# A change to a kernel

A Trainium2 kernel in raw Bass. Each change is traced through the code before it is run; then its result is given, and at the end why.

## The inputs

From the reference program:

~~~python
kernel_name = 'mk_decoder_postln_d2_seqx_r8_daa6f8'
~~~

The reference program's inputs, by name, type and shape:

~~~text
x: float32 [64, 64, 128]
ctx_1024: float32 [64, 64, 128]
mask_BxS2_bk0: bool [64, 64]
L0_attn_Wq: float32 [128, 128]
L0_attn_bq: float32 [128]
L0_attn_Wk: float32 [128, 128]
L0_attn_bk: float32 [128]
L0_attn_Wv: float32 [128, 128]
L0_attn_bv: float32 [128]
L0_attn_Wo: float32 [128, 128]
L0_attn_bo: float32 [128]
L0_attn_rel_bias: float32 [16, 257]
L0_xattn_Wq: float32 [128, 128]
L0_xattn_Wk: float32 [128, 128]
L0_xattn_Wv: float32 [128, 128]
L0_xattn_Wo: float32 [128, 128]
L0_ffn_Ws1: float32 [128, 64]
L0_ffn_Ws2: float32 [64, 128]
L0_ffn_W1: float32 [8, 128, 64]
L0_ffn_W2: float32 [8, 64, 128]
L0_ffn_Wr: float32 [128, 8]
L1_attn_proj_mat: float32 [8, 128]
L1_attn_Wq: float32 [128, 128]
L1_attn_bq: float32 [128]
L1_attn_Wk: float32 [128, 128]
L1_attn_bk: float32 [128]
L1_attn_Wv: float32 [128, 128]
L1_attn_bv: float32 [128]
L1_attn_Wo: float32 [128, 128]
L1_attn_bo: float32 [128]
L1_xattn_g1: float32 [128]
L1_xattn_b1: float32 [128]
L1_xattn_g2: float32 [128]
L1_xattn_b2: float32 [128]
L1_xattn_Wq: float32 [128, 1024]
L1_xattn_Wkv: float32 [128, 2048]
L1_xattn_Wout: float32 [1024, 128]
L1_ffn_norm1_w: float32 [128]
L1_ffn_w1: float32 [512, 128]
L1_ffn_act_scale: float32 [1]
L1_ffn_act_bias: float32 [1]
L1_ffn_norm2_w: float32 [512]
L1_ffn_w2: float32 [128, 512]
~~~

## The kernel

This version passes the check below. Parts that the changes do not touch are left out, as marked.

~~~python
from contextlib import ExitStack
import numpy as np
import concourse.bass as bass
from concourse import mybir
F32 = mybir.dt.float32
BF16 = mybir.dt.bfloat16
I32 = mybir.dt.int32
ALU = mybir.AluOpType
ACT = mybir.ActivationFunctionType
AX = mybir.AxisListType
P = 128
S = 64
B = 64
H = 16
DH = 8
NT = B * S // P
T = 4
G = NT // T
GB = 2 * T
PAIRS = H // 2
# ... lines 21 to 31 left out
def columns(widths):
    at, where = 0, {}
    for name, width in widths.items():
        where[name] = (at, at + width)
        at += width
    return where, at
class Count:
    def __init__(self, i, per):
        self.i, self.per = i, per
    def __call__(self, n):
        assert 1 <= n <= self.per
        return self.i * self.per + n
class Chain:
    def __init__(self, eng, sem, i, per):
        self.eng, self.sem, self.at, self.n = eng, sem, Count(i, per), 0
    def __call__(self, ins):
        self.n += 1
        ins.then_inc(self.sem, 1)
        self.eng.wait_ge(self.sem, self.at(self.n))
class Norm:
    def __init__(self, sb):
        self.sums, self.stats, self.moments = sb("sums", [P, T, P]), sb("stats", [P, T, 6]), sb("mom", [P, T, 2])
def residual_step(nc, c, norm, step, tile, t, branch, x):
    step(nc.vector.tensor_tensor(norm.sums[:, t, :], branch, x, ALU.add))
# ... lines 56 to 63 stand in the diff
    nc.vector.tensor_scalar(c["stream"][:, bass.ds(i * T, T), :], norm.sums[:, :, :], 1.0, None, ALU.mult)
    for t in range(T):
        last = nc.vector.bn_aggr(norm.moments[:, t, :], norm.stats[:, t, :])
    step(last)
    return keep_moments(nc, c, norm, i)
def keep_moments(nc, c, norm, i):
    return nc.vector.tensor_scalar(c["moments"][:, bass.ds(i * T, T), :], norm.moments[:, :, :], 1.0, None, ALU.mult)
def attention_phase(nc, ctx, c, name, cross):
    sb = lambda n, shape, dt=F32: ctx.enter_context(nc.sbuf_tensor(f"{name}_{n}", shape, dt))
    sem = lambda n: c["sem"](f"{name}_{n}")
    w = c["w"]
    k = c["const"]
    stream, moments, rstd, ps = c["stream"], c["moments"], c["rstd"], c["psum"]
    pre = "c_" if cross else "a_"
    scale = float(DH) ** -0.5
    xs = sb("xs", [P, T, P])
    xT = sb("xT", [P, T * P])
    QT = sb("QT", [P, T * P])
    KT = sb("KT", [P, T * P])
    KX = sb("KX", [P, 2, 2, H, S])
    V2 = sb("V2", [P, GB, PAIRS, VW])
    prob = sb("prob", [P, 2, H, S])
    probT = sb("probT", [P, 2, PAIRS, P])
    top = sb("top", [P, 2, H])
    inv = sb("inv", [P, 2, H])
    ao = sb("ao", [P, 2, P])
    aoT = sb("aoT", [P, 2, P])
    norm = Norm(sb)
    if cross:
# ... lines 93 to 101 stand in the diff
            @block.sync
# ... lines 103 to 135 stand in the diff
                                                (cT if cross else xT)[:, b * S:(b + 1) * S], w(pre + "wv"), start=True, stop=True)
                last.then_inc(s["v_ps"], 1)
            def scores(g, t):
                tile = Count(g, T)
                pe.wait_ge(s["kx"], tile(t + 1))
                if t == 0:
                    pe.wait_ge(s["proj_sb"], Count(g, 2)(2))
                elif t == 1:
                    pe.wait_ge(s["v_sb"], Count(g, 1)(1))
                else:
                    pe.wait_ge(s["shifted"], tile(t - 1))
                for half in range(2):
                    for b in range(2):
                        last = nc.tensor.matmul(
                            ps[b * S:(b + 1) * S, 2 * (t % 2) + half, :], QT[:, t * P + b * S:t * P + (b + 1) * S],
                            KX[:, t % 2, b, half * 8:half * 8 + 8, :], start=True, stop=True)
                last.then_inc(s["scores"], 1)
            def turn_probs(g, t):
                pe.wait_ge(s["exped"], Count(g, T)(t + 1))
                if t >= 1:
                    pe.wait_ge(s["pT_sb"], Count(g, T)(t))
                for j in range(PAIRS):
                    last = nc.tensor.transpose(ps[:, 4 + j // 4, (j % 4) * P:(j % 4 + 1) * P],
                                               prob[:, t % 2, 2 * j:2 * j + 2, :], k("ident"))
                last.then_inc(s["pT_ps"], 1)
            def turn_out(g, t):
                pe.wait_ge(s["ao_ready"], Count(g, T)(t + 1))
                nc.tensor.transpose(ps[:, 6, 256:256 + P], ao[:, t % 2, :], k("ident")).then_inc(s["aoT_ps"], 1)
# ... lines 164 to 166 left out
                if t == T - 1:
                    last.then_inc(s["out_ps"], 1)
            def weigh(g, t):
                pe.wait_ge(s["pT_sb"], Count(g, T)(t + 1))
                for j in range(PAIRS):
                    for b in range(2):
                        last = nc.tensor.matmul(ps[b * S:(b + 1) * S, 6, j * VW:(j + 1) * VW],
                                                probT[:, t % 2, j, b * S:(b + 1) * S],
# ... lines 175 to 205 stand in the diff
                main(g, True)
# ... lines 207 to 224 stand in the diff
                                     scale=scale if cross else 1.0).then_inc(s["exped"], 1)
            def turned_probs(g, t):
                act.wait_ge(s["pT_ps"], Count(g, T)(t + 1))
                nc.scalar.copy(probT[:, t % 2, :, :], ps[:, 4:6, :].rearrange("p a (b q) -> p (a b) q", b=4)
                               ).then_inc(s["pT_sb"], 1)
            def turned_out(g, t):
# ... lines 231 to 251 stand in the diff
            main(G - 1, False)
        @block.vector
        def _(dve):
            def stage(g):
                for t in range(T):
                    tile = g * T + t
                    last = nc.vector.tensor_scalar(xs[:, t, :], stream[:, bass.ds(tile, 1), :],
# ... lines 259 to 264 stand in the diff
                else:
# ... lines 266 to 275 stand in the diff
                dve.wait_ge(s["v_ps"], Count(g, 1)(1))
                for q in range(2):
                    for par in range(2):
                        src = ps[par * S:(par + 1) * S, 2 + q, :].rearrange("p (b j e d) -> p b j e d", b=4, e=2, d=DH)[:, :, :, par, :]
                        dst = V2[par * S:(par + 1) * S, 4 * q:4 * q + 4, :, par * DH:(par + 1) * DH]
                        if cross:
                            last = nc.vector.tensor_copy(dst, src)
                        else:
                            bv = w("a_bv")[par * S:(par + 1) * S, :].rearrange("p (j e d) -> p j e d", e=2, d=DH)[:, :, par, :]
                            last = nc.vector.tensor_tensor(dst, src, bv.unsqueeze(1).to_broadcast([S, 4, PAIRS, DH]), ALU.add)
                last.then_inc(s["v_sb"], 1)
            def soften(g, t):
                step = Chain(dve, s["softening"], g * T + t, SOFTENING)
                dve.wait_ge(s["scores"], Count(g, T)(t + 1))
                if t >= 2:
                    dve.wait_ge(s["pT_ps"], Count(g, T)(t - 1))
                sc = ps[:, 2 * (t % 2):2 * (t % 2) + 2, :].rearrange("p a (h q) -> p (a h) q", q=S)
                if not cross:
                    step(nc.vector.tensor_tensor(prob[:, t % 2, :, :], sc, c["relbias"][:, :, :], ALU.add))
                    sc = prob[:, t % 2, :, :]
                step(nc.vector.tensor_reduce(top[:, t % 2, :], sc, AX.X, ALU.max))
                nc.vector.tensor_tensor(prob[:, t % 2, :, :], sc, top[:, t % 2, :].unsqueeze(2).to_broadcast([P, H, S]),
                                        ALU.subtract).then_inc(s["shifted"], 1)
            def divide(g, t):
                dve.wait_ge(s["pv_ps"], Count(g, T)(t + 1))
                pv = ps[:, 6, 0:PAIRS * VW].rearrange("p (j v) -> p j v", v=VW)
                nc.vector.reciprocal(inv[:, t % 2, :].rearrange("p (j e) -> p j e", e=2), pv[:, :, 2 * DH:VW]
                                     ).then_inc(s["inverse"], 1)
                dve.wait_ge(s["inverse"], Count(g, T)(t + 1))
                nc.vector.tensor_tensor(
                    ao[:, t % 2, :].rearrange("p (j e d) -> p j e d", e=2, d=DH),
                    pv[:, :, 0:2 * DH].rearrange("p j (e d) -> p j e d", e=2),
# ... lines 308 to 334 stand in the diff
            soften(0, 0)
            with dve.Fori(0, G - 1) as g:
                main(g, True)
            main(G - 1, False)
# ... lines 339 to 349 stand in the diff
                nc.gpsimd.tensor_tensor(
# ... lines 351 to 364 stand in the diff
def stage_tiles(nc, c, xs, i):
    for t in range(T):
        tile = i * T + t
        last = nc.vector.tensor_scalar(xs[:, t, :], c["stream"][:, bass.ds(tile, 1), :], c["moments"][:, bass.ds(tile, 1), 0],
                                       c["rstd"][:, bass.ds(tile, 1)], ALU.subtract, ALU.mult)
    return last
def experts_phase(nc, ctx, c, name):
    sb = lambda n, shape, dt=F32: ctx.enter_context(nc.sbuf_tensor(f"{name}_{n}", shape, dt))
    s = {n: c["sem"](f"{name}_{n}") for n in (
        "staged xT_ps xT_sb logits_ps pad_zero gap expgap prob up pick relu_done gated hidden down_ps down_sb y_ps "
        "steps tile_done turn_done").split()}
    w, ps = c["w"], c["psum"]
    E, F = 8, 64
    C = E * F // P
    xs, xT, norm = sb("xs", [P, T, P]), sb("xT", [P, T * P]), Norm(sb)
# ... lines 380 to 383 left out
    STEPS = 5 + 2 * T
    with nc.Block() as block:
        @block.tensor
        def _(pe):
            pe.wait_ge(s["pad_zero"], 1)
            with pe.Fori(0, G) as i:
                one, up, down = Count(i, 1), Count(i, C + 1), Count(i, C)
                pe.wait_ge(s["staged"], one(1))
                for t in range(T):
                    last = nc.tensor.transpose(ps[:, 0, t * P:(t + 1) * P], xs[:, t, :], c["const"]("ident"))
                last.then_inc(s["xT_ps"], 1)
                pe.wait_ge(s["xT_sb"], one(1))
# ... lines 396 to 429 left out
                last.then_inc(s["y_ps"], 1)
                pe.wait_ge(s["turn_done"], one(1))
        @block.scalar
        def _(act):
            with act.Fori(0, G) as i:
                one, up, down = Count(i, 1), Count(i, C + 1), Count(i, C)
                act.wait_ge(s["xT_ps"], one(1))
                nc.scalar.copy(xT[:, :], ps[:, 0, :]).then_inc(s["xT_sb"], 1)
# ... lines 438 to 458 left out
                nc.scalar.copy(yT[:, :], ps[:, 6, :]).then_inc(s["down_sb"], 1)
                act.wait_ge(s["turn_done"], one(1))
        @block.vector
        def _(dve):
            nc.vector.memset(hid[:, C, :], 0.0).then_inc(s["pad_zero"], 1)
            with dve.Fori(0, G) as i:
                one, up, down = Count(i, 1), Count(i, C + 1), Count(i, C)
                step = Chain(dve, s["steps"], i, STEPS)
                stage_tiles(nc, c, xs, i).then_inc(s["staged"], 1)
# ... lines 468 to 486 left out
                for t in range(T):
                    if t == 0:
                        dve.wait_ge(s["y_ps"], one(1))
                    residual_step(nc, c, norm, step, i * T + t, t, ps[:, 7, t * P:(t + 1) * P], xs[:, t, :]).then_inc(s["tile_done"], 1)
                dve.wait_ge(s["tile_done"], Count(i, T)(T))
                assert step.n == STEPS, step.n
                keep_moments(nc, c, norm, i).then_inc(s["turn_done"], 1)
                dve.wait_ge(s["turn_done"], one(1))
def fourier_phase(nc, ctx, c, name):
    sb = lambda n, shape, dt=F32: ctx.enter_context(nc.sbuf_tensor(f"{name}_{n}", shape, dt))
    s = {n: c["sem"](f"{name}_{n}") for n in (
        "consts v_zero staged xT_ps xT_sb qkv_ps qk_sb v_sb z_ps reduced wrapped feats kv_ps kv_sb kvT_ps kvT_sb o_ps o_sb "
        "y_ps yT_sb yt_ps steps tile_done turn_done").split()}
    w, ps = c["w"], c["psum"]
# ... lines 501 to 507 left out
    xs, xT, norm = sb("xs", [P, T, P]), sb("xT", [P, T * P]), Norm(sb)
# ... lines 509 to 520 left out
    STEPS = UPG + 2 * T
    with nc.Block() as block:
        @block.tensor
        def _(pe):
            pe.wait_ge(s["consts"], 6)
            with pe.Fori(0, G) as i:
# ... lines 527 to 605 left out
                for par in range(2):
                    for q in range(Q4):
                        if par == 0:
                            pe.wait_ge(s["o_sb"], quarter(q + 1))
                        at = (par * Q4 + q) * P
# ... lines 611 to 613 left out
                last.then_inc(s["y_ps"], 1)
                pe.wait_ge(s["yT_sb"], one(1))
                for t in range(T):
                    last = nc.tensor.transpose(ps[:, 7, t * P:(t + 1) * P], yT[:, t * P:(t + 1) * P], c["const"]("ident"))
                last.then_inc(s["yt_ps"], 1)
                pe.wait_ge(s["turn_done"], one(1))
        @block.scalar
        def _(act):
# ... lines 622 to 625 left out
            with act.Fori(0, G) as i:
                one, per_tile, unit, quarter = Count(i, 1), Count(i, T), Count(i, UPG), Count(i, Q4)
                act.wait_ge(s["xT_ps"], one(1))
                nc.scalar.copy(xT[:, :], ps[:, 6, :]).then_inc(s["xT_sb"], 1)
                act.wait_ge(s["qkv_ps"], one(1))
                nc.scalar.activation(qT[:, :], ps[:, 4, :], ACT.Identity, bias=qb[:, :], scale=turn_scale)
                nc.scalar.activation(kT[:, :], ps[:, 5, :], ACT.Identity, bias=kb[:, :], scale=turn_scale).then_inc(s["qk_sb"], 1)
                def features(n):
# ... lines 634 to 650 left out
                    nc.scalar.activation(cos, view(wrap[:, n % 2, :]), ACT.Sin, bias=half_pi[:, :], scale=-TWO_PI).then_inc(s["feats"], 1)
                for n in range(UPG):
                    features(n)
                    v = n - T * KU
                    if n < T * KU:
                        if n % 2 == 0 and n >= 2:
# ... lines 657 to 660 left out
                            nc.scalar.copy(kvs[:, :, :, :], ps[:, 4:6, :].rearrange("p a (b e m) -> p (a b) e m", b=2, e=2)).then_inc(s["kv_sb"], 1)
                    elif v == 0:
                        act.wait_ge(s["kv_ps"], per_tile(T))
                        act.wait_ge(s["kvT_ps"], per_tile(T - 1))
                        nc.scalar.copy(kvs[:, :, :, :], ps[:, 4:6, :].rearrange("p a (b e m) -> p (a b) e m", b=2, e=2)).then_inc(s["kv_sb"], 1)
                act.wait_ge(s["y_ps"], one(1))
                nc.scalar.activation(yT[:, :].rearrange("p (t b s) -> p b t s", b=2, s=S),
                                     ps[:, 6, :].rearrange("p (b t s) -> p b t s", b=2, s=S), ACT.Identity,
                                     bias=w("f_bo")).then_inc(s["yT_sb"], 1)
                act.wait_ge(s["turn_done"], one(1))
        @block.vector
        def _(dve):
# ... lines 673 to 675 left out
            with dve.Fori(0, G) as i:
                one, per_tile, unit, quarter = Count(i, 1), Count(i, T), Count(i, UPG), Count(i, Q4)
                step = Chain(dve, s["steps"], i, STEPS)
                stage_tiles(nc, c, xs, i).then_inc(s["staged"], 1)
# ... lines 680 to 685 left out
                last.then_inc(s["v_sb"], 1)
# ... lines 687 to 714 left out
                for t in range(T):
                    if t == 0:
                        dve.wait_ge(s["yt_ps"], one(1))
                    residual_step(nc, c, norm, step, i * T + t, t, ps[:, 7, t * P:(t + 1) * P], xs[:, t, :]).then_inc(s["tile_done"], 1)
                dve.wait_ge(s["tile_done"], per_tile(T))
                assert step.n == STEPS, step.n
                keep_moments(nc, c, norm, i).then_inc(s["turn_done"], 1)
                dve.wait_ge(s["turn_done"], one(1))
        @block.gpsimd
        def _(pool):
            nc.gpsimd.tensor_tensor(projX[:, :, :], w("f_proj").unsqueeze(1).to_broadcast([P, H, M]),
                                    c["const"]("headmask").unsqueeze(2).to_broadcast([P, H, M]), ALU.mult).then_inc(s["consts"], 1)
def latents_phase(nc, ctx, c, name):
# ... lines 728 to 734 stand in the diff
    momc = sb("momc", [P, NT, 2])
    rstd2, rstdc = sb("rstd2", [P, NT]), sb("rstdc", [P, NT])
    keep, drop, bias = sb("keep", [P, NT]), sb("drop", [P, NT]), sb("bias", [P, B])
    A, N = sb("A", [P, H, P]), sb("N", [P, H, P])
    ident, ident16 = c["const"]("ident"), c["ident16"]
    ones16, ones32 = sb("ones16", [P, P], BF16), sb("ones32", [P, P])
    with ExitStack() as early:
        load = lambda n, shape, dt=F32: early.enter_context(nc.sbuf_tensor(f"{name}_{n}", shape, dt))
        mats = load("mats", [P, 4, PAIRS, P])
        cs = load("cs", [P, NT, P])
        mask = load("mask", [P, NT + B], mybir.dt.uint8)
        stats, momt = load("stats2", [P, T, 6]), load("momt", [P, T, 2])
        with nc.Block() as block:
            @block.sync
            def _(sp):
                sp.dma_start(mats[:, :, :, :], c["l_mats"]).then_inc(s["mats_in"], 16)
                sp.dma_start(mask[:, :], c["mask"]).then_inc(s["mats_in"], 16)
                sp.dma_start(cs[:, :, :], c["ctx"]).then_inc(s["ctx_in"], 16)
            @block.tensor
            def _(pe):
                pe.wait_ge(s["mats_in"], 32)
                for h in range(H):
# ... lines 757 to 760 left out
                    at = (h % 8 // 2) * P
                    nc.tensor.matmul(ps[:, par, at:at + P], mats[r, 0, h // 2, :], mats[r, 1, h // 2, :], start=True, stop=True)
# ... lines 763 to 766 left out
            def _(act):
                for q in range(2):
                    act.wait_ge(s["ab_ps"], q + 1)
                    for par in range(2):
                        heads = slice(8 * q + par, 8 * q + 8, 2)
                        nc.scalar.activation(A[:, heads, :], ps[:, par, :].rearrange("p (h d) -> p h d", d=P), ACT.Copy,
                                             scale=0.125).then_inc(s["ab_sb"], 1)
                        nc.scalar.copy(N[:, heads, :], ps[:, 2 + par, :].rearrange("p (h d) -> p h d", d=P)).then_inc(s["ab_sb"], 1)
# ... lines 775 to 778 left out
            def _(dve):
# ... lines 780 to 790 left out
                dve.wait_ge(s["ctx_in"], 16)
                with dve.Fori(0, G) as i:
                    step = Chain(dve, s["prep_steps"], i, 2)
# ... lines 794 to 796 left out
                    dve.sem_inc(s["taken"], 1)
# ... lines 798 to 800 left out
                    nc.vector.tensor_scalar(momc[:, bass.ds(i * T, T), :], momt[:, :, :], 1.0, None, ALU.mult).then_inc(s["prep"], 1)
                dve.wait_ge(s["prep"], G + 2)
                nc.vector.tensor_scalar(rstdc[:, :], momc[:, :, 1], LN_EPS, None, ALU.add).then_inc(s["stats2"], 1)
# ... lines 804 to 809 left out
    craw, xs = sb("craw", [P, T, P]), sb("xs", [P, T, P])
    gx = sb("gx", [P, 2, T, P])
    XT, XT16 = sb("XT", [P, GB, 2, S]), sb("XT16", [P, GB, 2 * S], BF16)
    X = sb("X", [P, GB, P])
    th, th16 = sb("th", [P, GB, H, S]), sb("th16", [P, GB, H, S], BF16)
    top, diag = sb("top", [P, 4, PAIRS]), sb("diag", [P, 3, PAIRS, P], BF16)
    prob = sb("prob", [P, 4, 2, 512])
    recip = sb("recip", [P, 2, 512])
    share = sb("share", [P, 2, 2, 2, 512])
# ... lines 819 to 823 left out
    with nc.Block() as block:
        @block.sync
        def _(sp):
            sp.dma_start(craw[:, :, :], c["ctx"][:, 0:T, :]).then_inc(s["ctx_in"], 16)
            with sp.Fori(1, G) as i:
                sp.wait_ge(s["scaled"], i)
                sp.dma_start(craw[:, :, :], c["ctx"][:, bass.ds(i * T, T), :]).then_inc(s["ctx_in"], 16)
        @block.tensor
        def _(pe):
            def heads(g, gathered):
                one, head = Count(g, 1), Count(g, H)
                pe.wait_ge(s["staged"], one(1))
# ... lines 836 to 841 left out
                for h in range(H):
                    if h in BETWEEN and gathered is not None:
                        gather(gathered, BETWEEN[h])
                    if h >= 4:
                        pe.wait_ge(s["th_sb"], head(h - 3))
                    nc.tensor.matmul(ps[:, h % 4, :], A[:, h, :], XT[:, :, 1, :], start=True, stop=True).then_inc(s["th_ps"], 1)
            def keys_back(g):
                for b in range(GB):
                    last = nc.tensor.transpose(ps[:, 4 + b // 4, (b % 4) * P:(b % 4 + 1) * P], XT[:, b, :, :], ident)
                last.then_inc(s["X_ps"], 1)
            def rough(g, b):
                if b == 0:
                    pe.wait_ge(s["th16"], Count(g, H)(H))
                    pe.wait_ge(s["XT16"], Count(g, 1)(1))
                else:
                    pe.wait_ge(s["top"], Count(g, GB)(b))
                for j in range(PAIRS):
                    last = nc.tensor.matmul(ps[:, j // 4, (j % 4) * P:(j % 4 + 1) * P], th16[:, b, 2 * j:2 * j + 2, :],
                                            XT16[:, b, :], start=True, stop=True)
                last.then_inc(s["rough"], 1)
            def scores(g, b):
                batch = Count(g, GB)
                if b >= 1:
                    pe.wait_ge(s["exped"], batch(b))
                for q in range(2):
                    nc.tensor.matmul(ps[:, 2 + q, :], XT[:, b, :, :], th[:, b, 8 * q:8 * q + 8, :], start=True, stop=False)
                pe.wait_ge(s["diag"], batch(b + 1))
                for q in range(2):
                    last = nc.tensor.matmul(ps[:, 2 + q, :], ones16[:, :], diag[:, b % 3, 4 * q:4 * q + 4, :], start=False, stop=True)
                last.then_inc(s["scores"], 1)
            def sums(g, p):
                pe.wait_ge(s["exped"], Count(g, GB)(2 * p + 2))
# ... lines 874 to 880 stand in the diff
                        last = nc.tensor.matmul(ps[at:at + 32, 6 + p % 2, :], ones32[:, 0:32], prob[:, (2 * p + b) % 4, q, :],
                                                start=True, stop=True)
                last.then_inc(s["sums"], 1)
            def gather(g, b):
                if b == 0:
                    pe.wait_ge(s["X_sb"], Count(g, 1)(1))
                else:
                    pe.wait_ge(s["px_sb"], Count(g, GB)(b))
                for q in range(2):
                    last = nc.tensor.matmul(ps[:, 4 + q, :], X[:, b, :], prob[:, b % 4, q, :], start=True, stop=True)
                last.then_inc(s["px_ps"], 1)
            def start(g):
                keys_back(g)
                rough(g, 0)
                rough(g, 1)
            def main(g):
                for b in range(GB):
                    scores(g, b)
                    if b + 2 < GB:
                        rough(g, b + 2)
                    if b % 2 == 1:
                        sums(g, b // 2)
                    if b >= LAG:
                        gather(g, b - LAG)
            def combine(g):
                pe.wait_ge(s["px_sb"], Count(g, GB)(GB))
                for h in range(H):
                    last = nc.tensor.matmul(ps[:, 6, :], N[:, h, :], px[:, h, :, :], start=(h == 0), stop=(h == H - 1))
                last.then_inc(s["y_ps"], 1)
            def finish(g):
                pe.wait_ge(s["yT_sb"], Count(g, 1)(1))
                for t in range(T):
                    last = nc.tensor.transpose(ps[:, 7, t * P:(t + 1) * P], yT[:, t * P:(t + 1) * P], ident)
                last.then_inc(s["yt_ps"], 1)
# ... lines 915 to 928 left out
        def _(act):
            def heads(g):
# ... lines 931 to 933 left out
                nc.scalar.copy(XT[:, :, 0, :], ps[:, 1, :].rearrange("p (b s) -> p b s", s=S)).then_inc(s["XT_sb"], 1)
                for h in range(H):
                    act.wait_ge(s["th_ps"], head(h + 1))
                    nc.scalar.copy(th[:, :, h, :], ps[:, h % 4, :].rearrange("p (b s) -> p b s", s=S)).then_inc(s["th_sb"], 1)
                    if h == 0:
                        act.wait_ge(s["XT_sb"], one(1))
                        nc.scalar.copy(XT16[:, :, :], XT[:, :, :, :].rearrange("p b a s -> p b (a s)")).then_inc(s["XT16"], 1)
            def main(g):
                batch = Count(g, GB)
                for b in range(GB):
                    act.wait_ge(s["scores"], batch(b + 1))
                    if b >= 4:
                        act.wait_ge(s["px_ps"], batch(b - 3))
                    nc.scalar.activation(prob[:, b % 4, :, :], ps[:, 2:4, :], ACT.Exp,
                                         bias=bias_now[:, b:b + 1]).then_inc(s["exped"], 1)
            def finish(g):
                act.wait_ge(s["y_ps"], Count(g, 1)(1))
                nc.scalar.copy(yT[:, :], ps[:, 6, :]).then_inc(s["yT_sb"], 1)
# ... lines 952 to 959 left out
        def _(dve):
            def prepare(g, after):
                if after is not None:
                    dve.wait_ge(s["latT_ps"], after)
                dve.wait_ge(s["ctx_in"], 16 * g + 32)
                for t in range(T):
                    tile = g * T + t
                    nc.vector.tensor_scalar(lat[:, t, :], c["stream"][:, bass.ds(tile, 1), :], c["moments"][:, bass.ds(tile, 1), 0],
                                            rstd2[:, bass.ds(tile, 1)], ALU.subtract, ALU.mult)
                    nc.vector.tensor_scalar(xs[:, t, :], c["stream"][:, bass.ds(tile, 1), :], c["moments"][:, bass.ds(tile, 1), 0],
                                            c["rstd"][:, bass.ds(tile, 1)], ALU.subtract, ALU.mult)
# ... lines 971 to 976 left out
                nc.vector.tensor_scalar(c["stream"][:, bass.ds(g * T, T), :], xs[:, :, :], 1.0, None, ALU.mult)
            def heads(g, gathered):
                head = Count(g, H)
                for h in range(H):
                    if h in BETWEEN and gathered is not None:
                        divide(gathered, BETWEEN[h])
                    dve.wait_ge(s["th_sb"], head(h + 1))
                    nc.vector.tensor_copy(th16[:, :, h, :], th[:, :, h, :]).then_inc(s["th16"], 1)
            def divide(g, b):
                batch = Count(g, GB)
                dve.wait_ge(s["px_ps"], batch(b + 1))
                dve.wait_ge(s["share"], Count(g, 2 * GB)(2 * b + 2))
                nc.vector.tensor_tensor(px[:, :, b, :], ps[:, 4:6, :].rearrange("p a (h s) -> p (a h) s", s=S),
                                        share[:, (b // 2) % 2, b % 2, :, :].rearrange("p a (h s) -> p (a h) s", s=S),
                                        ALU.mult).then_inc(s["px_sb"], 1)
            def row_tops(g, b):
                dve.wait_ge(s["rough"], Count(g, GB)(b + 1))
                nc.vector.tensor_reduce(top[:, b % 4, :], ps[:, 0:2, :].rearrange("p a (j n) -> p (a j) n", n=P), AX.X, ALU.max,
                                        negate=True).then_inc(s["top"], 1)
            def invert(g, p):
                dve.wait_ge(s["sums"], Count(g, BP)(p + 1))
                if p >= 2:
                    dve.wait_ge(s["share"], Count(g, 2 * GB)(4 * p - 4))
                nc.vector.reciprocal(recip[:, p % 2, :], ps[:, 6 + p % 2, :]).then_inc(s["recip"], 1)
# ... lines 1001 to 1005 left out
            def main(g, prepare_next):
                for b in range(GB):
                    if b + 2 < GB:
                        row_tops(g, b + 2)
                    if b % 2 == 1:
                        invert(g, b // 2)
                    if b >= LAG:
                        divide(g, b - LAG)
# ... lines 1014 to 1024 stand in the diff
            start(0)
            with dve.Fori(0, G - 1) as g:
                main(g, True)
                dve.wait_ge(s["exped"], Count(g, GB)(GB))
                nc.vector.tensor_scalar(bias_now[:, :], bias[:, bass.ds((g + 1) * GB, GB)], 1.0, None, ALU.mult)
                heads(g + 1, g)
                start(g + 1)
                finish(g)
# ... lines 1033 to 1037 left out
        def _(pool):
            wide = lambda a: a.unsqueeze(1).to_broadcast([P, T, P])
            group = lambda a, g: a[:, bass.ds(g * T, T)].unsqueeze(2).to_broadcast([P, T, P])
            def prepare(g, part):
# ... lines 1042 to 1044 left out
                elif part == 1:
                    nc.gpsimd.tensor_tensor(gx[:, 1, :, :], cx[:, :, :], wide(w("l_g1")), ALU.mult).then_inc(s["prep0"], 1)
                elif part == 2:
                    pool.wait_ge(s["prep0"], Count(g, 1)(1))
                    nc.gpsimd.tensor_tensor(lat[:, :, :], gx[:, 0, :, :], wide(w("l_b2")), ALU.add)
                elif part == 3:
                    nc.gpsimd.tensor_tensor(cx[:, :, :], gx[:, 1, :, :], wide(w("l_b1")), ALU.add).then_inc(s["prep1"], 1)
                elif part == 4:
                    pool.wait_ge(s["prep1"], Count(g, 1)(1))
                    nc.gpsimd.tensor_tensor(gx[:, 0, :, :], cx[:, :, :], group(keep, g), ALU.mult)
                elif part == 5:
                    nc.gpsimd.tensor_tensor(gx[:, 1, :, :], lat[:, :, :], group(drop, g), ALU.mult).then_inc(s["prep2"], 1)
                elif part == 6:
                    pool.wait_ge(s["prep2"], Count(g, 1)(1))
                    nc.gpsimd.tensor_tensor(cx[:, :, :], gx[:, 0, :, :], gx[:, 1, :, :], ALU.add).then_inc(s["staged"], 1)
            def shift(g, b):
                pool.wait_ge(s["top"], Count(g, GB)(b + 1))
                if b >= 3:
                    pool.wait_ge(s["scores"], Count(g, GB)(b - 2))
                nc.gpsimd.tensor_tensor(diag[:, b % 3, :, :], ident16[:, :].unsqueeze(1).to_broadcast([P, PAIRS, P]),
                                        top[:, b % 4, :].unsqueeze(2).to_broadcast([P, PAIRS, P]), ALU.mult).then_inc(s["diag"], 1)
            def spread(g, p):
                pool.wait_ge(s["recip"], Count(g, BP)(p + 1))
                if p >= 2:
                    pool.wait_ge(s["px_sb"], Count(g, GB)(2 * p - 2))
                pool.sem_inc(s["taken"], 1)
                for n in range(4):
                    nc.gpsimd.partition_broadcast(share[:, p % 2, n // 2, n % 2, :], recip[32 * n:32 * n + 1, p % 2, :], P
                                                  ).then_inc(s["share"], 1)
                    pool.wait_ge(s["share"], Count(g, 2 * GB)(4 * p + n + 1))
                    pool.sem_inc(s["taken"], 1)
# ... lines 1076 to 1093 left out
def bitlinear_phase(nc, ctx, c, name):
    sb = lambda n, shape, dt=F32: ctx.enter_context(nc.sbuf_tensor(f"{name}_{n}", shape, dt))
    s = {n: c["sem"](f"{name}_{n}") for n in (
        "mags mag_ps quant ws_ready staged ss1 root1 x_ready x_ps x_sb h_ps r_sb h_sb g_sb ss2 root2 q_ready q_ps q_sb y_ps "
        "tile_done turn_done steps wsteps taken out1").split()}
    w, ps = c["w"], c["psum"]
# ... lines 1100 to 1103 left out
    xs, norm = sb("xs", [P, T, P]), Norm(sb)
# ... lines 1105 to 1114 left out
    EARLY, STEPS = 4, 2 * (3 + 6) + 3 * T
# ... lines 1116 to 1125 left out
    with nc.Block() as block:
        def down(pe, per_tile, t):
# ... lines 1128 to 1131 left out
            if t == T - 1:
                last.then_inc(s["y_ps"], 1)
# ... lines 1134 to 1190 left out
        def _(dve):
# ... lines 1192 to 1206 left out
            with dve.Fori(0, G) as i:
                one, per_tile = Count(i, 1), Count(i, T)
                step = Chain(dve, s["steps"], i, STEPS)
                wide = lambda a, n: a.unsqueeze(2).to_broadcast([P, T, n])
                stage_tiles(nc, c, xs, i).then_inc(s["staged"], 1)
# ... lines 1212 to 1233 left out
    var_ready = c["sem"](f"{name}_var_ready")
    root_ready = c["sem"](f"{name}_root_ready")
# ... lines 1236 to 1247 left out
    normed = c["sem"]("normed")
    stored = c["sem"]("stored")
# ... lines 1250 to 1255 left out
                nc.vector.tensor_scalar(y[:, bass.ds(i, 1), :], c["stream"][:, bass.ds(i, 1), :], c["moments"][:, bass.ds(i, 1), 0],
                                        c["rstd"][:, bass.ds(i, 1)], ALU.subtract, ALU.mult).then_inc(normed, 1)
# ... lines 1258 to 1263 left out
def build(nc, ins, out, upto=6, start=0):
# ... lines 1265 to 1267 left out
    with ExitStack() as ctx:
        sb = lambda n, shape, dt=F32: ctx.enter_context(nc.sbuf_tensor(n, shape, dt))
        late, const = sb("late_weights", [P, n_w - n_early]), sb("const", [P, n_c])
        def weight(n):
            lo, hi = where_w[n]
            return early[:, lo:hi] if hi <= n_early else late[:, lo - n_early:hi - n_early]
        taken = []
        def semaphore(n):
            taken.append(nc.alloc_semaphore(name=n))
# ... lines 1277 to 1281 left out
        c = {
            "sem": semaphore,
            "w": weight, "const": lambda n: const[:, slice(*where_c[n])],
            "stream": sb("stream", [P, NT, P]), "moments": sb("moments", [P, NT, 2]), "rstd": sb("rstd", [P, NT]),
            "bq_scaled": sb("bq_scaled", [P, 1]), "ident16": sb("ident16", [P, P], BF16),
            "psum": ctx.enter_context(nc.psum_tensor("psum", [P, 8, 512], F32)),
# ... lines 1288 to 1385 left out
~~~

## The check

Each version is built for the chip and then run in the instruction-level simulator with its race detector on. The run must end, and the outputs must be finite and agree with the reference within bounds. A version can fail by a data race, a semaphore race, a deadlock, NaN or inf, wrong values, a read of memory that it has not written, or a refusal by the build. The simulator fills memory that was never written with NaN and refuses most reads of bytes that still belong to an earlier tile.

## Change 1, to the kernel above

~~~diff
--- before.py
+++ after.py
@@ -56,8 +56,9 @@
     step(nc.vector.bn_stats(norm.stats[:, t, :], norm.sums[:, t, :]))
     nc.vector.tensor_scalar(c["stream"][:, bass.ds(tile, 1), :], norm.sums[:, t, :], 1.0, None, ALU.mult)
     return nc.vector.bn_aggr(norm.moments[:, t, :], norm.stats[:, t, :])
-def residual_group(nc, c, norm, step, i, branch, x):
-    step(nc.vector.tensor_tensor(norm.sums[:, :, :], branch, x, ALU.add))
+def residual_group(nc, c, norm, step, i, branch, x, branch_read):
+    nc.vector.tensor_tensor(norm.sums[:, :, :], branch, x, ALU.add).then_inc(branch_read, 1)
+    step.eng.wait_ge(branch_read, step.at.i + 1)
     for t in range(T):
         last = nc.vector.bn_stats(norm.stats[:, t, :], norm.sums[:, t, :])
     step(last)
@@ -93,9 +94,16 @@
         cs = sb("cs", [P, T, P])
         cT = sb("cT", [P, T * P])
         ropes = sb("ropes", [P, 4, T * P])
-    names = ("staged xT_ps xT_sb proj_ps proj_sb v_ps v_sb kx scores softening shifted exped pT_ps pT_sb pv_ps inverse "
+    ahead_of = sb("ahead_of", [P, 4 if cross else 2, T * P])
+    if cross:
+        PIECES = [None, None, ("c_wq", xT), ("c_wk", cT), ("c_wqr", xT), ("c_wkr", cT)]
+        SLOT = {2: 0, 4: 1, 3: 2, 5: 3}
+    else:
+        PIECES = [None, ("a_wk", xT), ("a_wq", xT)]
+    PN = len(PIECES)
+    names = ("staged piece_ps piece_sb proj_sb v_ps v_sb kx scores softening shifted exped pT_ps pT_sb pv_ps inverse out_read "
              "ao_ready aoT_ps aoT_sb out_ps steps v_zero v_ones").split()
-    s = {n: sem(n) for n in names + ("ctx_in cT_sb cT_ps roped".split() if cross else [])}
+    s = {n: sem(n) for n in names + ("ctx_in roped".split() if cross else [])}
     SOFTENING = 1 if cross else 2
     with nc.Block() as block:
         if cross:
@@ -103,33 +111,25 @@
             def _(sp):
                 sp.dma_start(cs[:, :, :], c["ctx"][:, 0:T, :]).then_inc(s["ctx_in"], 16)
                 with sp.Fori(1, G) as i:
-                    sp.wait_ge(s["cT_ps"], i)
+                    sp.wait_ge(s["piece_ps"], Count(i - 1, PN)(2))
                     sp.dma_start(cs[:, :, :], c["ctx"][:, bass.ds(i * T, T), :]).then_inc(s["ctx_in"], 16)
         @block.tensor
         def _(pe):
-            def columns_of(g):
-                pe.wait_ge(s["staged"], Count(g, 1)(1))
-                for t in range(T):
-                    last = nc.tensor.transpose(ps[:, 0, t * P:(t + 1) * P], xs[:, t, :], k("ident"))
-                last.then_inc(s["xT_ps"], 1)
-                if cross:
-                    pe.wait_ge(s["ctx_in"], Count(g, 16)(16))
+            def piece(g, n):
+                if n == 0:
+                    pe.wait_ge(s["staged"], Count(g, 1)(1))
+                else:
+                    pe.wait_ge(s["piece_sb"], Count(g, PN)(n))
+                if PIECES[n] is None:
+                    if n == 1:
+                        pe.wait_ge(s["ctx_in"], Count(g, 16)(16))
                     for t in range(T):
-                        last = nc.tensor.transpose(ps[:, 1, t * P:(t + 1) * P], cs[:, t, :], k("ident"))
-                    last.then_inc(s["cT_ps"], 1)
-            def project_in(g):
-                pe.wait_ge(s["xT_sb"], Count(g, 1)(1))
-                if cross:
-                    pe.wait_ge(s["cT_sb"], Count(g, 1)(1))
-                    for bank, (weight, columns) in enumerate((("c_wq", xT), ("c_wqr", xT), ("c_wk", cT), ("c_wkr", cT))):
-                        last = nc.tensor.matmul(ps[:, bank, :], w(weight), columns[:, :], start=True, stop=True)
+                        last = nc.tensor.transpose(ps[:, 7, t * P:(t + 1) * P], (xs if n == 0 else cs)[:, t, :], k("ident"))
+                    last.then_inc(s["piece_ps"], 1)
                 else:
-                    nc.tensor.matmul(ps[:, 1, :], w("a_wq"), xT[:, :], start=True, stop=True)
-                    last = nc.tensor.matmul(ps[:, 0, :], w("a_wk"), xT[:, :], start=True, stop=True)
-                last.then_inc(s["proj_ps"], 1)
+                    weight, columns = PIECES[n]
+                    nc.tensor.matmul(ps[:, 7, :], w(weight), columns[:, :], start=True, stop=True).then_inc(s["piece_ps"], 1)
             def values(g):
-                if cross:
-                    pe.wait_ge(s["roped"], Count(g, 1)(1))
                 for b in range(GB):
                     for par in range(2):
                         last = nc.tensor.matmul(ps[par * S:(par + 1) * S, 2 + b // 4, (b % 4) * P:(b % 4 + 1) * P],
@@ -175,31 +175,35 @@
                                                 V2[:, 2 * t + b, j, :], start=True, stop=True)
                 last.then_inc(s["pv_ps"], 1)
             def main(g, ahead):
+                def ahead_piece(n):
+                    if ahead and n < PN:
+                        piece(g + 1, n)
                 for t in range(T):
                     if t + 1 < T:
                         scores(g, t + 1)
-                    if t == T - 1 and ahead:
+                    elif ahead:
                         pe.wait_ge(s["shifted"], Count(g, T)(T - 1))
-                        columns_of(g + 1)
+                        scores(g + 1, 0)
+                    ahead_piece(3 * t if t < 2 else PN)
                     turn_probs(g, t)
-                    if t == T - 1 and ahead:
-                        project_in(g + 1)
+                    ahead_piece(3 * t + 1 if t < 2 else PN)
                     if t >= 1:
                         turn_out(g, t - 1)
-                    if t == T - 1 and ahead and not cross:
-                        values(g + 1)
+                    ahead_piece(3 * t + 2 if t < 2 else PN)
+                    if t == 1 and ahead:
+                        pe.wait_ge(s["piece_sb"], Count(g + 1, PN)(PN))
                     if t >= 1:
                         project_out(g, t - 1)
                     weigh(g, t)
-                if ahead and cross:
+                if ahead:
                     values(g + 1)
                 turn_out(g, T - 1)
                 project_out(g, T - 1)
                 if ahead:
-                    scores(g + 1, 0)
+                    pe.wait_ge(s["out_read"], Count(g, 1)(1))
             pe.wait_ge(s["v_ones"], 1)
-            columns_of(0)
-            project_in(0)
+            for n in range(PN):
+                piece(0, n)
             values(0)
             scores(0, 0)
             with pe.Fori(0, G - 1) as g:
@@ -207,18 +211,25 @@
             main(G - 1, False)
         @block.scalar
         def _(act):
-            def columns_of(g):
-                act.wait_ge(s["xT_ps"], Count(g, 1)(1))
-                nc.scalar.copy(xT[:, :], ps[:, 0, :]).then_inc(s["xT_sb"], 1)
-                if cross:
-                    act.wait_ge(s["cT_ps"], Count(g, 1)(1))
-                    nc.scalar.copy(cT[:, :], ps[:, 1, :]).then_inc(s["cT_sb"], 1)
-            def project_in(g):
-                if not cross:
-                    act.wait_ge(s["proj_ps"], Count(g, 1)(1))
-                    nc.scalar.activation(KT[:, :], ps[:, 0, :], ACT.Identity, bias=w("a_bk")).then_inc(s["proj_sb"], 1)
-                    nc.scalar.activation(QT[:, :], ps[:, 1, :], ACT.Identity, bias=c["bq_scaled"][:, :],
-                                         scale=scale).then_inc(s["proj_sb"], 1)
+            def piece(g, n):
+                act.wait_ge(s["piece_ps"], Count(g, PN)(n + 1))
+                if PIECES[n] is None:
+                    nc.scalar.copy((xT if n == 0 else cT)[:, :], ps[:, 7, :]).then_inc(s["piece_sb"], 1)
+                elif cross:
+                    nc.scalar.copy(ahead_of[:, SLOT[n], :], ps[:, 7, :]).then_inc(s["piece_sb"], 1)
+                elif n == 1:
+                    nc.scalar.activation(ahead_of[:, 0, :], ps[:, 7, :], ACT.Identity, bias=w("a_bk")).then_inc(s["piece_sb"], 1)
+                else:
+                    nc.scalar.activation(ahead_of[:, 1, :], ps[:, 7, :], ACT.Identity, bias=c["bq_scaled"][:, :],
+                                         scale=scale).then_inc(s["piece_sb"], 1)
+            def take_over(g, first):
+                act.wait_ge(s["piece_sb"], Count(g, PN)(PN))
+                if not first:
+                    act.wait_ge(s["kx"], Count(g - 1, T)(T))
+                nc.scalar.copy(KT[:, :], ahead_of[:, 0, :]).then_inc(s["proj_sb"], 1)
+                if not first:
+                    act.wait_ge(s["scores"], Count(g - 1, T)(T))
+                nc.scalar.copy(QT[:, :], ahead_of[:, 1, :]).then_inc(s["proj_sb"], 1)
             def exponent(g, t):
                 act.wait_ge(s["shifted"], Count(g, T)(t + 1))
                 nc.scalar.activation(prob[:, t % 2, :, :], prob[:, t % 2, :, :], ACT.Exp,
@@ -231,21 +242,27 @@
                 act.wait_ge(s["aoT_ps"], Count(g, T)(t + 1))
                 nc.scalar.copy(aoT[:, t % 2, :], ps[:, 6, 256:256 + P]).then_inc(s["aoT_sb"], 1)
             def main(g, ahead):
-                for t in range(T):
-                    if t == T - 1 and ahead:
-                        columns_of(g + 1)
+                def ahead_piece(n):
+                    if ahead and n < PN:
+                        piece(g + 1, n)
+                for t in range(T):
+                    ahead_piece(3 * t if t < 2 else PN)
                     turned_probs(g, t)
-                    if t == T - 1 and ahead:
-                        project_in(g + 1)
+                    ahead_piece(3 * t + 1 if t < 2 else PN)
                     if t >= 1:
                         turned_out(g, t - 1)
                     if t + 1 < T:
                         exponent(g, t + 1)
-                turned_out(g, T - 1)
+                    ahead_piece(3 * t + 2 if t < 2 else PN)
+                    if t == T - 2 and ahead and not cross:
+                        take_over(g + 1, False)
                 if ahead:
                     exponent(g + 1, 0)
-            columns_of(0)
-            project_in(0)
+                turned_out(g, T - 1)
+            for n in range(PN):
+                piece(0, n)
+            if not cross:
+                take_over(0, True)
             exponent(0, 0)
             with act.Fori(0, G - 1) as g:
                 main(g, True)
@@ -259,6 +276,7 @@
                                                    moments[:, bass.ds(tile, 1), 0], rstd[:, bass.ds(tile, 1)],
                                                    ALU.subtract, ALU.mult)
                 last.then_inc(s["staged"], 1)
+            def keep_staged(g):
                 dve.wait_ge(s["staged"], Count(g, 1)(1))
                 if cross:
                     nc.vector.tensor_scalar(stream[:, bass.ds(g * T, T), :], xs[:, :, :], 1.0, None, ALU.mult)
@@ -266,10 +284,10 @@
                     nc.vector.tensor_tensor(stream[:, bass.ds(g * T, T), :], xs[:, :, :],
                                             w("a_bo").unsqueeze(1).to_broadcast([P, T, P]), ALU.add)
             def rope(g):
-                dve.wait_ge(s["proj_ps"], Count(g, 1)(1))
+                dve.wait_ge(s["piece_sb"], Count(g, PN)(PN))
                 for n, tab in enumerate(("cos", "sin", "cos", "sin")):
                     last = nc.vector.tensor_tensor(
-                        ropes[:, n, :].rearrange("p (b s) -> p b s", s=S), ps[:, n, :].rearrange("p (b s) -> p b s", s=S),
+                        ropes[:, n, :].rearrange("p (b s) -> p b s", s=S), ahead_of[:, n, :].rearrange("p (b s) -> p b s", s=S),
                         k(tab).unsqueeze(1).to_broadcast([P, GB, S]), ALU.mult)
                 last.then_inc(s["roped"], 1)
             def values(g):
@@ -308,27 +326,30 @@
                     inv[:, t % 2, :].rearrange("p (j e) -> p j e", e=2).unsqueeze(3).to_broadcast([P, PAIRS, 2, DH]),
                     ALU.mult).then_inc(s["ao_ready"], 1)
             def main(g, ahead):
+                if ahead:
+                    stage(g + 1)
                 for t in range(T):
                     if t + 1 < T:
                         soften(g, t + 1)
-                    if t == T - 1 and ahead and cross:
+                    elif ahead:
+                        soften(g + 1, 0)
+                    if t == 0 and ahead:
+                        keep_staged(g + 1)
+                    if t == 1 and ahead and cross:
                         rope(g + 1)
                     divide(g, t)
-                    if t == 0 and ahead:
-                        stage(g + 1)
                 if ahead:
                     values(g + 1)
                 dve.wait_ge(s["out_ps"], Count(g, 1)(1))
-                residual_group(nc, c, norm, Chain(dve, s["steps"], g, 3), g, ps[:, 7, :].rearrange("p (t d) -> p t d", d=P),
-                               stream[:, bass.ds(g * T, T), :])
-                if ahead:
-                    soften(g + 1, 0)
+                residual_group(nc, c, norm, Chain(dve, s["steps"], g, 2), g, ps[:, 7, :].rearrange("p (t d) -> p t d", d=P),
+                               stream[:, bass.ds(g * T, T), :], s["out_read"])
             nc.vector.memset(V2[:, :, :, :], 0.0).then_inc(s["v_zero"], 1)
             dve.wait_ge(s["v_zero"], 1)
             nc.vector.memset(V2[0:S, :, :, 2 * DH:2 * DH + 1], 1.0)
             nc.vector.memset(V2[S:P, :, :, 2 * DH + 1:VW], 1.0).then_inc(s["v_ones"], 1)
             dve.wait_ge(s["v_ones"], 1)
             stage(0)
+            keep_staged(0)
             if cross:
                 rope(0)
             values(0)
@@ -339,11 +360,10 @@
         @block.gpsimd
         def _(pool):
             def keys(g, t):
+                if t == 0 and cross:
+                    pool.wait_ge(s["roped"], Count(g, 1)(1))
+                    nc.gpsimd.tensor_tensor(KT[:, :], ropes[:, 2, :], ropes[:, 3, :], ALU.add).then_inc(s["proj_sb"], 1)
                 if t == 0:
-                    if cross:
-                        pool.wait_ge(s["roped"], Count(g, 1)(1))
-                        nc.gpsimd.tensor_tensor(KT[:, :], ropes[:, 2, :], ropes[:, 3, :], ALU.add).then_inc(s["proj_sb"], 1)
-                        nc.gpsimd.tensor_tensor(QT[:, :], ropes[:, 0, :], ropes[:, 1, :], ALU.add).then_inc(s["proj_sb"], 1)
                     pool.wait_ge(s["proj_sb"], Count(g, 2)(1))
                 if t >= 2:
                     pool.wait_ge(s["scores"], Count(g, T)(t - 1))
@@ -351,14 +371,20 @@
                     KX[:, t % 2, :, :, :],
                     KT[:, t * P:(t + 1) * P].rearrange("p (b s) -> p b s", s=S).unsqueeze(2).to_broadcast([P, 2, H, S]),
                     k("headmask").unsqueeze(1).unsqueeze(3).to_broadcast([P, 2, H, S]), ALU.mult).then_inc(s["kx"], 1)
+            def queries(g):
+                if cross:
+                    nc.gpsimd.tensor_tensor(QT[:, :], ropes[:, 0, :], ropes[:, 1, :], ALU.add).then_inc(s["proj_sb"], 1)
             def main(g, ahead):
                 for t in range(1, T):
                     keys(g, t)
                 if ahead:
-                    if cross:
-                        pool.wait_ge(s["scores"], Count(g, T)(T))
+                    pool.wait_ge(s["scores"], Count(g, T)(T - 1))
+                    pool.wait_ge(s["kx"], Count(g, T)(T))
                     keys(g + 1, 0)
+                    pool.wait_ge(s["scores"], Count(g, T)(T))
+                    queries(g + 1)
             keys(0, 0)
+            queries(0)
             with pool.Fori(0, G - 1) as g:
                 main(g, True)
             main(G - 1, False)
@@ -728,7 +754,7 @@
     sb = lambda n, shape, dt=F32: ctx.enter_context(nc.sbuf_tensor(f"{name}_{n}", shape, dt))
     s = {n: c["sem"](f"{name}_{n}") for n in (
         "mats_in ab_ps ab_sb stats2 root2 ctx_in prep prep_steps consts staged scaled latT_ps latT_sb ctxT_ps XT_sb X_ps X_sb "
-        "th_ps th_sb th16 rough top diag scores exped sums share px_ps px_sb recip y_ps yT_sb yt_ps steps out_read prep0 prep1 prep2 taken XT16").split()}
+        "th_ps th_sb th16 rough top diag scores exped sums share px_ps px_sb recip y_ps yT_sb yt_ps steps out_read bank_free prep0 prep1 prep2 taken XT16").split()}
     w, ps = c["w"], c["psum"]
     norm = Norm(sb)
     lat, cx = sb("lat", [P, T, P]), sb("cx", [P, T, P])
@@ -874,7 +900,7 @@
                 if p >= 2:
                     pe.wait_ge(s["recip"], Count(g, BP)(p - 1))
                 if p == 1:
-                    pe.wait_ge(s["out_read"], Count(g, 1)(1))
+                    pe.wait_ge(s["bank_free"], Count(g, 1)(1))
                 for b in range(2):
                     for q in range(2):
                         at = 32 * (2 * b + q)
@@ -1014,11 +1040,12 @@
                     if b == 0 and prepare_next:
                         prepare(g + 1, Count(g, 1)(1))
             def finish(g):
-                step = Chain(dve, s["steps"], g, 3)
+                step = Chain(dve, s["steps"], g, 2)
                 dve.wait_ge(s["yt_ps"], Count(g, 1)(1))
                 residual_group(nc, c, norm, step, g, ps[:, 7, :].rearrange("p (t d) -> p t d", d=P),
-                               c["stream"][:, bass.ds(g * T, T), :]).then_inc(s["out_read"], 1)
-            dve.sem_inc(s["out_read"], 1)
+                               c["stream"][:, bass.ds(g * T, T), :], s["out_read"])
+                dve.sem_inc(s["bank_free"], 1)
+            dve.sem_inc(s["bank_free"], 1)
             prepare(0, None)
             nc.vector.tensor_scalar(bias_now[:, :], bias[:, 0:GB], 1.0, None, ALU.mult)
             heads(0, None)
~~~

### Trace

1. Hunks in order.
- `residual_group`: the add now increments `branch_read`, with a DVE wait at `step.at.i + 1`; chain steps drop from 3 to 2.
- Attention setup: new SBUF tile `ahead_of` ([P,2 or 4,512] fp32); `PIECES`, `SLOT`; new semaphores `piece_ps piece_sb out_read`.
- SP: `cs` reload gated by `piece_ps`.
- PE: transposes and projections move from banks 0-3 to bank 7; `scores(g+1,0)` moves before `turn_probs(g,3)`; `values(g+1)` comes right after the loop of `main` in both phases; an `out_read` wait is added.
- ACT: `piece`, `take_over`; `exponent(g+1,0)` precedes the last `turned_out`.
- DVE: `stage` starts `main`; `keep_staged` is split off; `rope` reads `ahead_of`; `soften(g+1,0)` moves earlier.
- Pool: `keys(g+1,0)` and `queries`.
- Latents: `bank_free` replaces the old use of `out_read`.

2. `residual_group`: group 0 waits `out_read >= 1`, group 1 waits 2, group 7 waits 8. There is one increment per group, by DVE. The two later `step` calls match `Chain(..., 2)`: for g=3 they wait 7 and 8. `bn_stats` reads `sums` only after the add has completed, so the Trainium skill's warning on same-engine read-after-write is met. `keep_moments` still follows `step(last)`.

3. `ahead_of` costs 8 KiB per partition in cross and 4 KiB in self. The total cannot be formed, but the visible cross tiles come to about 70 KiB, while latents holds `th`, `th16`, `prob`, `share`, `A` and `N` at about 96 KiB in those alone. Whether phases release their tiles is in left-out lines. Semaphores: self 23 before and 23 after; cross 27 before and 25 after; latents plus one. The total does not grow.

4. SP: trip i=1 waits `Count(0,6)(2)` = 2, i=7 waits 38. Those are the completions of piece 1, the transposes of `cs`. PE waits `ctx_in >= 16g+16`. Closed by `sp.wait_ge(s["piece_ps"], Count(i - 1, PN)(2))`.

5. Are the pieces right? In cross they are wq, wk, wqr, wkr at n=2..5, put in slots 0, 2, 1, 3; `rope` applies cos, sin, cos, sin to q, qr, k, kr. This equals the old bank order. `cs` and `cT` are evaluated only in cross. In self, `ahead_of` 0 is K with `a_bk` and 1 is Q with the scaled bias. Copies match. PE writes PSUM, ACT reads it, and Pool touches only SBUF.

6. Bank 7 among pieces: piece n>0 waits `piece_sb` n of its group, so ACT's read of piece n-1 is done. Does piece(1,0) meet ACT's read of the last piece of group 0? It waits only `staged`. But `scores(0,0)` earlier on PE waits `proj_sb >= 2`, which follows `take_over` (self) or rope after `piece_sb` PN (cross). Closed.

7. Bank 7 between pieces and output: cross runs pieces 0-2 at t=0 and 3-5 at t=1; self 0-2 at t=0. `project_out(g,0)` first occurs at t=1, after the wait on `Count(g + 1, PN)(PN)` (12 for g=0 cross). The DVE read of bank 7 is followed by `out_read`, and PE waits g+1 before the next `main`, whose first bank 7 write is piece(g+2,0). At g=6 the wait is 7, and `main(7, False)` writes bank 7 only after it. No two engines share bank 7.

8. Banks 0 and 1: `scores(g+1,0)` follows the wait `shifted >= 4g+3`, so `soften(g,2)` has finished reading. Banks 2 and 3: `values(g+1)` follows `weigh(g,3)`, which waits `pT_sb` 4g+4, behind `exped` and `shifted` 4g+4. The removed `roped` wait protected projections in banks 2 and 3, no longer there. `scores(g+1,1)` waits `v_sb` g+2.

9. `prob` slot 0: `soften(g+1,0)` has no `pT_ps` wait. Can it overwrite what `turn_probs(g,2)` reads? DVE waits `scores` 4g+5, from matmuls issued after `turn_probs(g,2)`. The Trainium skill states that MATMULs start and complete in program order, a transpose being one. Closed. `soften(g+1,1)` similarly comes behind `turn_probs(g,3)`. Banks 4 and 5 for `turn_probs(g+1,0)` were released at the `pT_sb` wait in `weigh(g,3)`.

10. KT, QT, KX. `keys(g+1,0)` overwrites KX slot 0, last read by `scores(g,2)`: wait `scores >= 4g+3`. KX slot 1 is protected by the following wait on 4g+4. Self: ACT copies KT after `kx` 4g+4 and QT after `scores` 4g+4. Cross: Pool writes KT after `kx` 4g+4, QT after `scores` 4g+4. `proj_sb` g=1: KT makes 3 and Pool waits 3; QT makes 4 and PE waits 4. No other increments can satisfy those sums.

11. `ropes` and `ahead_of` reuse: `rope(g+1)` overwrites `ropes`, read by `keys(g,0)` and `queries(g)`. DVE passed `scores` 4g+1, behind `proj_sb` 2g+2. ACT's piece(g+2) writes `ahead_of` after `piece_ps`, behind PE's wait on `out_read` g+1, issued on DVE after `rope(g+1)`; DVE is strict FIFO. In self the ACT reads completed before `proj_sb`, which PE awaited.

12. `xs`, `xT`, `cT`: `stage(g+1)` overwrites `xs` after DVE passed `v_ps` of g, behind piece(g,0). ACT's new xT follows piece_ps of g+1, whose transposes follow `values(g)`. `stage` reads stream group g+1 before `keep_staged(g+1)` writes it, behind its `staged` wait; the residual for g touches group g only. `keep_staged` results are consumed many waited steps later.

13. Deadlock, t=1, cross: PE runs scores(g,2), piece 3, turn_probs 1, piece 4, turn_out 0, piece 5. ACT runs piece 3, turned_probs 1, piece 4, turned_out 0, exponent 2, piece 5. DVE runs soften 2 before the rope wait, so exponent 2 proceeds. `divide(g,0)` is already issued at t=0. No cycle. At t=0, `stage(g+1)` leads DVE, so piece 0 is fed.

14. Deadlock, t=3: PE's `scores(g+1,0)` needs keys and QT. ACT's `take_over` follows exponent 3, fed by soften 3, fed by scores(g,3), issued at t=2. Pool needs those scores, `kx`, and in cross rope from t=1, in self the KT copy of `take_over`. Then ACT passes exponent(g+1,0), fed by DVE before `divide(g,3)`; turned_out 3 follows, then `out_ps`, then `out_read`. No engine waits backwards. `main(7, False)` skips all ahead work and its waits.

15. Bank 6: `turn_out(g,t)` waits `ao_ready`, and `weigh(g+1,0)` comes after the last project_out. The wait inside that function is left out, but its order is unchanged.

16. Latents: `bank_free` is 1 before group 0, then 2 after `finish(0)`. PE at g=1 waits 2. The sequencer increment follows DVE's wait on `out_read`, so the bank 7 read has completed, not merely been issued. `out_read` now starts at 0, matching `step.at.i + 1`. Other waits on `out_read` could only be in left-out lines.

17. Every printed hazard closes. The riskiest new access is bank 7 shared by input pieces and output, closed by the `piece_sb` wait at t==1 and `pe.wait_ge(s["out_read"], Count(g, 1)(1))`. Next is the unguarded `prob` slot 0 write, closed by PE completion order. The remaining doubt lies in unseen space and left-out lines; the forecast is a pass.

Verdict before the run: it passes the check (chance of passing: 87 in 100).

### Result

The version passed the check.

## Why change 1 passed

A near version deadlocked:

~~~text
DeadlockException: Deadlock detected!
simulate(): machine quiescent with 19 timeline(s) still parked — deadlock:
  core 0 I-136: parked on SemWait { wait: SyncWait { sync_type: semaphore, id: 101, ant_name: Some("a_staged"), wait_mode: sem_ge_reg, wait_value: None, wait_reg: Some("PE_tmp_133") }, receive_overhead_ns: 29 }
  core 0 I-494: parked on SemWait { wait: SyncWait { sync_type: semaphore, id: 102, ant_name: Some("a_piece_ps"), wait_mode: sem_ge_reg, wait_value: None, wait_reg: Some("Activation_tmp_491") }, receive_overhead_ns: 8 }
[cut]
~~~

From that version to this one:

~~~diff
--- before.py
+++ after.py
@@ -104,5 +104,5 @@
     names = ("staged piece_ps piece_sb proj_sb v_ps v_sb kx scores softening shifted exped pT_ps pT_sb pv_ps inverse out_read "
              "ao_ready aoT_ps aoT_sb out_ps steps v_zero v_ones").split()
-    s = {n: sem(n) for n in names + ("ctx_in roped ctx_read".split() if cross else [])}
+    s = {n: sem(n) for n in names + ("ctx_in roped".split() if cross else [])}
     SOFTENING = 1 if cross else 2
     with nc.Block() as block:
@@ -112,5 +112,5 @@
                 sp.dma_start(cs[:, :, :], c["ctx"][:, 0:T, :]).then_inc(s["ctx_in"], 16)
                 with sp.Fori(1, G) as i:
-                    sp.wait_ge(s["ctx_read"], i)
+                    sp.wait_ge(s["piece_ps"], Count(i - 1, PN)(2))
                     sp.dma_start(cs[:, :, :], c["ctx"][:, bass.ds(i * T, T), :]).then_inc(s["ctx_in"], 16)
         @block.tensor
@@ -127,6 +127,4 @@
                         last = nc.tensor.transpose(ps[:, 7, t * P:(t + 1) * P], (xs if n == 0 else cs)[:, t, :], k("ident"))
                     last.then_inc(s["piece_ps"], 1)
-                    if n == 1:
-                        pe.sem_inc(s["ctx_read"], 1)
                 else:
                     weight, columns = PIECES[n]
@@ -344,5 +342,5 @@
                     values(g + 1)
                 dve.wait_ge(s["out_ps"], Count(g, 1)(1))
-                residual_group(nc, c, norm, Chain(dve, s["steps"], g, 3), g, ps[:, 7, :].rearrange("p (t d) -> p t d", d=P),
+                residual_group(nc, c, norm, Chain(dve, s["steps"], g, 2), g, ps[:, 7, :].rearrange("p (t d) -> p t d", d=P),
                                stream[:, bass.ds(g * T, T), :], s["out_read"])
             nc.vector.memset(V2[:, :, :, :], 0.0).then_inc(s["v_zero"], 1)
@@ -382,4 +380,5 @@
                 if ahead:
                     pool.wait_ge(s["scores"], Count(g, T)(T - 1))
+                    pool.wait_ge(s["kx"], Count(g, T)(T))
                     keys(g + 1, 0)
                     pool.wait_ge(s["scores"], Count(g, T)(T))
~~~

The version holds because each DVE wait count matches what arrives. `residual_group` now makes only two calls of `step`, since the add increments `branch_read` instead. `Chain` waits for `i * per + n`. With `Chain(dve, s["steps"], g, 2)`, group 0 waits 1 and 2, and group 1 waits 3 and 4, which are the values its increments reach.

The near version kept `Chain(dve, s["steps"], g, 3)`. Group 0 still waited 1 and 2. In group 1 the first increment made 3 while DVE waited for 4, and only DVE increments `steps`. DVE therefore never reached main(2) and its `stage(3)`. `out_read` had already reached 2, so PE went on to piece(3,0) and waited there for `staged` 4, with 3 present. ACT waited for that piece. This matches the message, PE on `a_staged` and ACT on `a_piece_ps`. The printed part does not show DVE's wait, so its place comes from the counts. The deciding rule, that the per-trip stride must equal the increments per trip, comes from the code.

The near version also lacked the `kx` wait before `keys(g + 1, 0)` and gated `cs` with `pe.sem_inc(s["ctx_read"], 1)`. The Trainium skill's PSUM page says a sequencer increment does not signal completion. The message shows neither as a fault.

On a chip. No chip run of this version is shown, and a pass in the simulator leaves that open.

The trace in hindsight. The forecast was right. Step 2 decided it: it matched two `step` calls to a stride of 2, with waits 7 and 8 for g=3, which is exactly what the near version broke. Step 4 and step 10 close the other two differing places, by the completion-attached `piece_ps` and the `kx` wait at 4g+4. Steps 13 and 14 trace the engines without a cycle. Steps 3, 15 and 16 leaned in part on left-out lines: tile space, the wait inside `project_out`, and other waits on `out_read`. The pass settles those doubts for the simulator.

To carry over. When a change takes an increment out of a counted chain inside a loop, recount the increments per trip against the stride and run the second trip, since the first trip passes with a stride that is too large.
